# A change to a kernel

A Trainium2 kernel in Tile for eight cores. Each change is traced through the code before it is run; then its result is given, and at the end why.

## The inputs

From the reference program:

~~~python
kernel_name = 'mk_conv_preact_d1_conv_nchw256_269d1e'
_drawn_inputs = setup_float32
def setup_float32(seed: int = 0):
    np.random.seed(seed)
    _w = jnp.asarray
    def _rec_inputs():
        import jax
        import jax.numpy as jnp
        _gk = jax.random.key(0)
        x = -0.0003957 + 1 * jax.random.normal(jax.random.fold_in(_gk, 1), (16, 256, 56, 56), jnp.float32)
        return x
    x = _rec_inputs()
    def _L0_conv_setup():
        import jax, jax.numpy as jnp
        import numpy as np
        from jax import lax
        key = jax.random.key(0)
        k1, k2, k3 = jax.random.split(key, 3)
        N, Cin, H, W = (16, 256, 56, 56)
        K, Cout, ks = (4, 256, 3)
        x = jax.random.normal(k1, (N, Cin, H, W), dtype=jnp.float32)
        weight = jax.random.normal(k2, (K, Cout, Cin, ks, ks), dtype=jnp.float32)
        att_w = jax.random.normal(k3, (K, Cin), dtype=jnp.float32) * 0.02
        att_b = jnp.zeros((K,), dtype=jnp.float32)
        return {'x': x, 'weight': weight, 'att_w': att_w, 'att_b': att_b}
    _L0_conv_all = _L0_conv_setup()
    _L0_conv_in = {k: v for k, v in _L0_conv_all.items() if k in ('weight', 'att_w', 'att_b', )}
    del _L0_conv_all
    return {
        "x": x,
        "L0_conv_weight": _L0_conv_in["weight"],
        "L0_conv_att_w": _L0_conv_in["att_w"],
        "L0_conv_att_b": _L0_conv_in["att_b"],
    }
def setup_float32(seed=0):
    import zlib
    import numpy as np
    out = dict(_drawn_inputs(seed))
    spreads = {'L0_conv_att_b': (0.0, 0.319)}
    factors = {'L0_conv_att_w': 21.764}
    for name, (base, spread) in spreads.items():
        noise = np.random.default_rng([zlib.crc32(name.encode()), seed]).standard_normal(out[name].shape)
        drawn = base * np.exp(spread * noise) if base else spread * noise
        out[name] = jnp.asarray(drawn.astype(out[name].dtype))
    for name, factor in factors.items():
        out[name] = (out[name] * factor).astype(out[name].dtype)
    return out
def setup_inputs():
    return {k: jnp.asarray(v).astype(jnp.bfloat16) for k, v in setup_float32(0).items()}
~~~

## The kernel

This version passes the check below.

~~~python
import concourse.bass as bass
from concourse import mybir
from concourse.libnrt import PhysicalAddress, logical_to_physical_core_id, get_dma_mask_from_physical
BF = mybir.dt.bfloat16
F32 = mybir.dt.float32
ADD = mybir.AluOpType.add
SUB = mybir.AluOpType.subtract
MUL = mybir.AluOpType.mult
ACTF = mybir.ActivationFunctionType
POOL = mybir.EngineType.Pool
SP = mybir.EngineType.SP
PE = mybir.EngineType.PE
ACT = mybir.EngineType.Activation
DVE = mybir.EngineType.DVE
P = 128
NI = 2
HW = 56
MAXRP = 7
PITCH = 60
BLOCKS = [[7, 7, 7, 7], [7, 7, 7, 4, 3]]
RING = 5
NV = 3
EPS = 1e-5
def input_shard_spec():
    return {"x": (("core_a", "core_b", "hbm"), None, None, None)}
def kernel(tc, ins, outs):
    nc = tc.nc
    out = outs[0]
    x_d, w_d, aw_d, ab_d = ins["x"], ins["L0_conv_weight"], ins["L0_conv_att_w"], ins["L0_conv_att_b"]
    blocks = []
    for i in range(NI):
        r = 0
        for n in BLOCKS[i]:
            blocks.append((i, r, n))
            r += n
    steps = [(bi, c) for bi in range(len(blocks)) for c in range(2)]
    nsteps = len(steps)
    with (
        tc.sbuf_pool(name="const", bufs=1) as cp,
        tc.sbuf_pool(name="work", bufs=2) as wp,
        tc.psum_pool(name="ps", bufs=4) as pp,
    ):
        X = [cp.tile([P, 2, HW * HW], BF, name=f"x{i}") for i in range(NI)]
        W = [[cp.tile([P, 4, 128 * 9], BF, name=f"w{c}{h}") for h in range(2)] for c in range(2)]
        V = [cp.tile([P, 2, 4, MAXRP, PITCH], BF, name=f"v{i}") for i in range(NV)]
        U = [cp.tile([P, 2, 3, 2, 4, 128], BF, name=f"u{i}") for i in range(NI)]
        D = [cp.tile([P, 4, 128], BF, name=f"d{i}") for i in range(NI)]
        LAND = [cp.tile([P, 7, 2 * MAXRP * HW], BF, name=f"land{i}") for i in range(RING)]
        n2 = HW * HW // 2
        def load_x(i):
            for q in range(2):
                for h in (1, 0):
                    nc.sync.dma_start(
                        out=X[i][:, h, q * n2:(q + 1) * n2],
                        in_=x_d[i, h * 128:(h + 1) * 128, q * 28:(q + 1) * 28, :].rearrange("c h w -> c (h w)"),
                    )
        def load_w(c):
            for h in range(2):
                for k in range(4):
                    nc.sync.dma_start(
                        out=W[c][h][:, k, :],
                        in_=w_d[k, c * 128:(c + 1) * 128, h * 128:(h + 1) * 128, :, :].rearrange("o i a b -> o (i a b)"),
                    )
        with tc.manual_schedule(engines={SP}):
            load_x(0)
            load_w(0)
            load_w(1)
            load_x(1)
        aw = cp.tile([4, 256], BF, name="aw")
        nc.gpsimd.dma_start(out=aw[:], in_=aw_d[:, :])
        ab = cp.tile([1, 4], BF, name="ab")
        nc.gpsimd.dma_start(out=ab[:], in_=ab_d[:].rearrange("(o k) -> o k", o=1))
        ones = cp.tile([P, P], F32, name="ones")
        nc.vector.memset(ones[:], 1.0)
        dummy = cp.tile([P, 1], F32, name="dummy")
        nc.scalar.activation(out=dummy[:], in_=ones[:, 0:1], func=ACTF.Sigmoid)
        ident = cp.tile([P, P], BF, name="ident")
        nc.gpsimd.memset(ident[:], 0.0)
        nc.gpsimd.affine_select(out=ident[:], in_=ident[:], pattern=[[-1, P]], compare_op=mybir.AluOpType.not_equal,
                                fill=1.0, base=0, channel_multiplier=1)
        gmat = cp.tile([P, P], F32, name="gmat")
        nc.gpsimd.memset(gmat[:], 0.125)
        g3 = gmat[:].rearrange("p (g e) -> p g e", e=8)
        nc.gpsimd.affine_select(out=g3, in_=g3, pattern=[[-8, 16], [0, 8]], compare_op=mybir.AluOpType.is_ge,
                                fill=0.0, base=0, channel_multiplier=1)
        nc.gpsimd.affine_select(out=g3, in_=g3, pattern=[[8, 16], [0, 8]], compare_op=mybir.AluOpType.is_ge,
                                fill=0.0, base=7, channel_multiplier=-1)
        mhalf = cp.tile([P, 2], F32, name="mhalf")
        nc.gpsimd.memset(mhalf[:], -0.5)
        for v in V:
            v4 = v[:].rearrange("p h v r w -> p (h v r) w")
            nc.gpsimd.memset(v4[:, :, 0:2], 0.0)
            nc.gpsimd.memset(v4[:, :, 58:60], 0.0)
        awT = cp.tile([P, 2, 4], F32, name="awT")
        abf = cp.tile([1, 4], F32, name="abf")
        def att_consts():
            pst = pp.tile([P, 2, 512], F32, tag="ps", name="pst")
            for h in range(2):
                nc.tensor.matmul(pst[:, 0, h * 4:(h + 1) * 4], lhsT=aw[:, h * 128:(h + 1) * 128], rhs=ident[0:4, 0:4],
                                 start=True, stop=True)
            nc.vector.tensor_copy(out=awT[:].rearrange("p h k -> p (h k)"), in_=pst[:, 0, 0:8])
            nc.vector.tensor_copy(out=abf[:], in_=ab[:])
        S = {}
        def stat_tiles(i):
            S[i] = dict(
                st6=cp.tile([P, 2, 7, 6], F32, name=f"st6_{i}"), mv=cp.tile([P, 2, 2], F32, name=f"mv{i}"),
                me=cp.tile([P, 2, 2], F32, name=f"me{i}"), g=cp.tile([P, 2, 2], F32, name=f"g{i}"),
                var=cp.tile([P, 2], F32, name=f"var{i}"), sc=cp.tile([P, 2], F32, name=f"sc{i}"),
                bi=cp.tile([P, 2], F32, name=f"bi{i}"), pd=cp.tile([P, 2], F32, name=f"pd{i}"),
                pob=cp.tile([P, 2, P], F32, name=f"pob{i}"), att=cp.tile([P, 4], F32, name=f"att{i}"),
            )
        def stat(i, h, q):
            nc.vector.bn_stats(out=S[i]["st6"][:, h, q, :], in_=X[i][:, h, q * 448:(q + 1) * 448])
        def stat_end(i, h):
            t = S[i]
            mv, me = t["mv"], t["me"]
            nc.vector.bn_aggr(out=mv[:, h, :], in_=t["st6"][:, h, :, :].rearrange("p a b -> p (a b)"))
            nc.vector.tensor_copy(out=me[:, 0, h:h + 1], in_=mv[:, h, 0:1])
            nc.vector.scalar_tensor_tensor(out=me[:, 1, h:h + 1], in0=mv[:, h, 0:1], scalar=mv[:, h, 0:1], in1=mv[:, h, 1:2],
                                           op0=MUL, op1=ADD)
        def stat_act(i, h):
            acc = cp.tile([P, 2, 2], F32, name=f"acc{i}{h}")
            for q in range(2):
                junk = wp.tile([P, n2], BF, name="junk", bufs=1)
                nc.scalar.activation(out=junk[:], in_=X[i][:, h, q * n2:(q + 1) * n2], func=ACTF.Copy, scale=1.0 / (HW * HW),
                                     accum_out=acc[:, 0, q:q + 1])
                junk = wp.tile([P, n2], BF, name="junk", bufs=1)
                nc.scalar.activation(out=junk[:], in_=X[i][:, h, q * n2:(q + 1) * n2], func=ACTF.Square, scale=1.0 / HW,
                                     accum_out=acc[:, 1, q:q + 1])
            nc.vector.tensor_tensor(out=S[i]["me"][:, :, h], in0=acc[:, :, 0], in1=acc[:, :, 1], op=ADD)
        def norm_a(i):
            t = S[i]
            me, g, var = t["me"], t["g"], t["var"]
            psg = pp.tile([P, 2, 512], F32, tag="ps", name="psg")
            nc.tensor.matmul(psg[:, 0, 0:4], lhsT=gmat[:], rhs=me[:].rearrange("p a b -> p (a b)"), start=True, stop=True)
            nc.vector.tensor_copy(out=g[:].rearrange("p a b -> p (a b)"), in_=psg[:, 0, 0:4])
            nc.vector.tensor_tensor(out=var[:], in0=g[:, 0, :], in1=g[:, 0, :], op=MUL)
            nc.vector.tensor_tensor(out=var[:], in0=g[:, 1, :], in1=var[:], op=SUB)
            nc.vector.tensor_scalar(out=var[:], in0=var[:], scalar1=0.0, scalar2=EPS, op0=mybir.AluOpType.max, op1=ADD)
            nc.gpsimd.tensor_tensor(out=t["sc"][:], in0=var[:], in1=mhalf[:], op=mybir.AluOpType.pow)
            nc.vector.tensor_tensor(out=t["pd"][:], in0=me[:, 0, :], in1=g[:, 0, :], op=SUB)
        def norm_b(i):
            t = S[i]
            sc = t["sc"]
            for h in range(2):
                nc.vector.tensor_scalar(out=t["pob"][:, h, :], in0=ones[:], scalar1=t["pd"][:, h:h + 1], scalar2=sc[:, h:h + 1],
                                        op0=MUL, op1=MUL)
            nc.vector.scalar_tensor_tensor(out=t["bi"][:], in0=t["g"][:, 0, :], scalar=-1.0, in1=sc[:], op0=MUL, op1=MUL)
            psa = pp.tile([P, 2, 512], F32, tag="ps", name="psa")
            nc.tensor.matmul(psa[:, 0, 0:4], lhsT=ones[0:1, :], rhs=abf[:], start=True, stop=False)
            for h in range(2):
                nc.tensor.matmul(psa[:, 0, 0:4], lhsT=t["pob"][:, h, :], rhs=awT[:, h, :], start=False, stop=(h == 1))
            nc.scalar.activation(out=t["att"][:], in_=psa[:, 0, 0:4], func=ACTF.Sigmoid)
        def norm_c(i):
            for k in range(4):
                nc.vector.tensor_scalar(out=D[i][:, k, :], in0=ident[:], scalar1=S[i]["att"][:, k:k + 1], scalar2=0.5,
                                        op0=MUL, op1=MUL)
        def agg(i, c, kw):
            ps = pp.tile([P, 2, 512], F32, tag="ps", name="psw")
            for h in range(2):
                wv = W[c][h][:].rearrange("p k (i t) -> p k i t", t=9)
                for kh in range(3):
                    for k in range(4):
                        nc.tensor.matmul(ps[:, h, kh * 128:(kh + 1) * 128], lhsT=wv[:, k, :, kh * 3 + kw], rhs=D[i][:, k, :],
                                         start=(k == 0), stop=(k == 3))
            c0 = wp.tile([P, 2, 128], F32, name="c0")
            nc.scalar.copy(out=c0[:], in_=ps[:, :, 0:128])
            pg = ps[:, :, 0:384].rearrange("p h (g o) -> p h g o", g=3)
            for h in range(2):
                nc.scalar.mul(out=U[i][:, h, kw, c, 0:4:3, :], in_=pg[:, h, 0:3:2, :], mul=2.0)
            s = wp.tile([P, 2, 128], F32, name="s")
            nc.vector.tensor_tensor(out=s[:], in0=c0[:], in1=ps[:, :, 256:384], op=ADD)
            nc.vector.tensor_tensor(out=U[i][:, :, kw, c, 1, :], in0=s[:], in1=ps[:, :, 128:256], op=ADD)
            nc.vector.tensor_tensor(out=U[i][:, :, kw, c, 2, :], in0=s[:], in1=ps[:, :, 128:256], op=SUB)
        def xform(bi):
            i, rp0, n = blocks[bi]
            v = V[bi % NV]
            xn = wp.tile([P, 2, 2 * MAXRP + 2, HW], BF, name="xn")
            lo = 1 if rp0 == 0 else 0
            hi = 2 * n + 1 if 2 * (rp0 + n) == HW else 2 * n + 2
            if lo:
                nc.vector.memset(xn[:, :, 0, :], 0.0)
            if hi < 2 * n + 2:
                nc.vector.memset(xn[:, :, hi, :], 0.0)
            a = (2 * rp0 - 1 + lo) * HW
            for h in range(2):
                nc.vector.tensor_scalar(out=xn[:, h, lo:hi, :].rearrange("p r w -> p (r w)"),
                                        in0=X[i][:, h, a:a + (hi - lo) * HW],
                                        scalar1=S[i]["sc"][:, h:h + 1], scalar2=S[i]["bi"][:, h:h + 1], op0=MUL, op1=ADD)
            def d(j):
                return xn[:, :, j:j + 2 * n - 1:2, :]
            def o(j):
                return v[:, :, j, 0:n, 2:58]
            nc.vector.tensor_tensor(out=o(1), in0=d(1), in1=d(2), op=ADD)
            nc.vector.tensor_tensor(out=o(2), in0=d(2), in1=d(1), op=SUB)
            nc.vector.tensor_tensor(out=o(0), in0=d(0), in1=d(2), op=SUB)
            nc.vector.tensor_tensor(out=o(3), in0=d(3), in1=d(1), op=SUB)
        def conv(bi, c):
            i, rp0, rp = blocks[bi]
            v = V[bi % NV]
            n = rp * HW
            psb = pp.tile([P, 2, 512], F32, tag="ps", name="psb")
            psa = pp.tile([P, 2, 512], F32, tag="ps", name="psa2")
            for ps, slot, j in ((psb, 0, 1), (psb, 1, 2), (psa, 0, 0), (psa, 1, 3)):
                for q, (kw, h) in enumerate((kw, h) for kw in range(3) for h in range(2)):
                    nc.tensor.matmul(ps[:, slot, 0:n], lhsT=U[i][:, h, kw, c, j, :], rhs=v[:, h, j, 0:rp, 1 + kw:57 + kw],
                                     start=(q == 0), stop=(q == 5))
            m = MAXRP * HW
            a12 = wp.tile([P, 2, m], BF, name="a12")
            nc.scalar.copy(out=a12[:, :, 0:n], in_=psb[:, :, 0:n])
            a03 = wp.tile([P, 2, m], BF, name="a03")
            nc.scalar.copy(out=a03[:, :, 0:n], in_=psa[:, :, 0:n])
            tu = wp.tile([P, 2, m], BF, name="tu")
            nc.vector.tensor_tensor(out=tu[:, 0, 0:n], in0=a12[:, 0, 0:n], in1=a12[:, 1, 0:n], op=ADD)
            nc.vector.tensor_tensor(out=tu[:, 1, 0:n], in0=a12[:, 0, 0:n], in1=a12[:, 1, 0:n], op=SUB)
            r = wp.tile([P, 2, m], BF, name="r")
            nc.vector.tensor_tensor(out=r[:, :, 0:n], in0=tu[:, :, 0:n], in1=a03[:, :, 0:n], op=ADD)
            y = wp.tile([P, MAXRP, 2, HW], BF, name="y", bufs=4)
            yv = y[:, 0:rp].rearrange("p r e w -> p e r w")
            xv = X[i][:, c, 2 * rp0 * HW:2 * (rp0 + rp) * HW].rearrange("p (r e w) -> p e r w", r=rp, e=2)
            rv = r[:, :, 0:n].rearrange("p e (r w) -> p e r w", r=rp)
            nc.vector.tensor_tensor(out=yv, in0=rv, in1=xv, op=ADD)
            return y
        last_store = {}
        def ship(cc, s, y):
            bi, c = steps[s]
            i, rp0, rp = blocks[bi]
            e = 2 * rp * HW
            buf = LAND[s % RING][:, :, 0:e]
            ysrc = y[:, 0:rp].rearrange("p r e w -> p (r e w)")
            for arm in tc.SwitchCoreId([POOL, SP], n=128):
                rank = arm.logical % 8
                base = arm.logical - rank
                phys = [logical_to_physical_core_id(base + r, arm.node_id_4) for r in range(8)]
                if rank == 0:
                    if s >= RING:
                        for r in range(1, 8):
                            pa = PhysicalAddress.from_phys(phys[r], node_id=arm.node_id_4)
                            m = get_dma_mask_from_physical(phys[0], phys[r])
                            cc.remote_sem_update(cc.sems[nsteps + s], pid=pa.pnc, routing_id=pa.rid,
                                                 dma_engine_mask=m & -m, release=[LAND[s % RING][:]])
                    n = sum(bin(get_dma_mask_from_physical(phys[r], phys[0])).count("1") for r in range(1, 8))
                    cc.wait_inc(cc.sems[s], n, acquire=[buf])
                    o = out[:, c * 128:(c + 1) * 128, 2 * rp0:2 * (rp0 + rp), :].rearrange("n c h w -> c n (h w)")
                    nc.sync.dma_start(out=o[:, i, :], in_=ysrc)
                    nc.sync.dma_start(out=o[:, 2 + i:16:2, :], in_=buf)
                else:
                    pa = PhysicalAddress.from_phys(phys[0], node_id=arm.node_id_4)
                    m = get_dma_mask_from_physical(phys[rank], phys[0])
                    if s >= RING:
                        cc.wait_inc(cc.sems[nsteps + s], 1, acquire_for_writing=[LAND[s % RING][:]], block_collective=True)
                    cc.remote_dma(buf[:, rank - 1, :], ysrc, remote_sem=cc.sems[s],
                                  pid=pa.pnc, routing_id=pa.rid, dma_engine_mask=m)
        with (
            tc.collective(replica_groups=[list(range(8))], shared_outs=[t[:] for t in LAND], sems=2 * nsteps) as cc,
            tc.manual_schedule(engines={PE, ACT, DVE}),
        ):
            stat_tiles(0)
            stat_tiles(1)
            for q in range(7):
                stat(0, 0, q)
            stat_end(0, 0)
            stat_act(0, 1)
            att_consts()
            norm_a(0)
            norm_b(0)
            norm_c(0)
            xform(0)
            for kw in range(3):
                agg(0, 0, kw)
            s = 0
            y = conv(0, 0)
            ship(cc, 0, y)
            for kw in range(3):
                agg(0, 1, kw)
            xform(1)
            for s in range(1, nsteps):
                bi, c = steps[s]
                y = conv(bi, c)
                ship(cc, s, y)
                if c == 0 and bi + 1 < len(blocks):
                    if bi + 1 == 4 or bi > 0:
                        xform(bi + 1)
                if 1 <= s < 5:
                    for q in range(4 * (s - 1), min(14, 4 * s)):
                        stat(1, q // 7, q % 7)
                    if s == 4:
                        stat_end(1, 0)
                        stat_end(1, 1)
                if s == 5:
                    norm_a(1)
                    norm_b(1)
                    norm_c(1)
                if s in (5, 6, 7):
                    if s == 5:
                        agg(1, 0, 0)
                    if s == 6:
                        agg(1, 0, 1)
                        agg(1, 0, 2)
                    if s == 7:
                        for kw in range(3):
                            agg(1, 1, kw)
~~~

## The check

Each version is built for the chip and then run in the instruction-level simulator with its race detector on. The run must end, and the outputs must be finite and agree with the reference within bounds. A version can fail by a data race, a semaphore race, a deadlock, NaN or inf, wrong values, a read of memory that it has not written, or a refusal by the build. The simulator fills memory that was never written with NaN and refuses most reads of bytes that still belong to an earlier tile. Tile gives a tile its slot at its first write; tiles of one tag take their slots in the order in which the code first writes them, while other ready work may be reordered; a deadlock over slots is found when the kernel is built.

## Change 1, to the kernel above

~~~diff
--- before.py
+++ after.py
@@ -1,4 +1,4 @@
-import concourse.bass as bass
+from contextlib import ExitStack
 from concourse import mybir
 from concourse.libnrt import PhysicalAddress, logical_to_physical_core_id, get_dma_mask_from_physical
 BF = mybir.dt.bfloat16
@@ -18,7 +18,7 @@
 MAXRP = 7
 PITCH = 60
 BLOCKS = [[7, 7, 7, 7], [7, 7, 7, 4, 3]]
-RING = 5
+NL = 6
 NV = 3
 EPS = 1e-5
 def input_shard_spec():
@@ -39,28 +39,42 @@
         tc.sbuf_pool(name="const", bufs=1) as cp,
         tc.sbuf_pool(name="work", bufs=2) as wp,
         tc.psum_pool(name="ps", bufs=4) as pp,
+        ExitStack() as es,
     ):
         X = [cp.tile([P, 2, HW * HW], BF, name=f"x{i}") for i in range(NI)]
-        W = [[cp.tile([P, 4, 128 * 9], BF, name=f"w{c}{h}") for h in range(2)] for c in range(2)]
+        W = [cp.tile([P, 2, 4, 128 * 9], BF, name=f"w{c}") for c in range(2)]
         V = [cp.tile([P, 2, 4, MAXRP, PITCH], BF, name=f"v{i}") for i in range(NV)]
         U = [cp.tile([P, 2, 3, 2, 4, 128], BF, name=f"u{i}") for i in range(NI)]
         D = [cp.tile([P, 4, 128], BF, name=f"d{i}") for i in range(NI)]
-        LAND = [cp.tile([P, 7, 2 * MAXRP * HW], BF, name=f"land{i}") for i in range(RING)]
-        n2 = HW * HW // 2
+        LAND = [cp.tile([P, 7, 2 * MAXRP * HW], BF, name=f"land{i}") for i in range(NL)]
+        def landing(t, pattern):
+            return t[:].rearrange(pattern)[:, 0:7 * 2 * MAXRP * HW].rearrange("p (r e) -> p r e", r=7)
+        own = [t[:] for t in LAND]
+        freed = [landing(X[0], "p h e -> p (h e)"), landing(U[0], "p h k c j o -> p (h k c j o)"),
+                 landing(W[0], "p h k e -> p (h k e)"), landing(W[1], "p h k e -> p (h k e)")]
+        slots = own + own[0:2] + freed + own[2:6] + own[0:2]
+        grants = {6: (own[0:1], 2), 7: (own[1:2], 3), 8: (freed[0:2], 7), 10: (freed[2:4], 8), 12: (own[2:6], 9),
+                  16: (own[0:2], 10)}
+        gsem = {st: nsteps + j for j, st in enumerate(grants)}
+        lsem = nsteps + len(grants)
+        NQ = 4
+        nq = HW * HW // NQ
         def load_x(i):
-            for q in range(2):
-                for h in (1, 0):
+            for q in range(NQ):
+                for h in ((0, 1) if q < 3 else (1, 0)):
                     nc.sync.dma_start(
-                        out=X[i][:, h, q * n2:(q + 1) * n2],
-                        in_=x_d[i, h * 128:(h + 1) * 128, q * 28:(q + 1) * 28, :].rearrange("c h w -> c (h w)"),
+                        out=X[i][:, h, q * nq:(q + 1) * nq],
+                        in_=x_d[i, h * 128:(h + 1) * 128, q * 14:(q + 1) * 14, :].rearrange("c h w -> c (h w)"),
                     )
         def load_w(c):
             for h in range(2):
                 for k in range(4):
                     nc.sync.dma_start(
-                        out=W[c][h][:, k, :],
+                        out=W[c][:, h, k, :],
                         in_=w_d[k, c * 128:(c + 1) * 128, h * 128:(h + 1) * 128, :, :].rearrange("o i a b -> o (i a b)"),
                     )
+        cc = es.enter_context(tc.collective(replica_groups=[list(range(8))], shared_outs=[t[:] for t in (*LAND, *W, X[0], U[0])],
+                                            sems=lsem + 1))
         with tc.manual_schedule(engines={SP}):
             load_x(0)
             load_w(0)
@@ -103,31 +117,44 @@
         S = {}
         def stat_tiles(i):
             S[i] = dict(
-                st6=cp.tile([P, 2, 7, 6], F32, name=f"st6_{i}"), mv=cp.tile([P, 2, 2], F32, name=f"mv{i}"),
+                st6=cp.tile([P, 2, 8, 6], F32, name=f"st6_{i}"), mv=cp.tile([P, 2, 2], F32, name=f"mv{i}"),
                 me=cp.tile([P, 2, 2], F32, name=f"me{i}"), g=cp.tile([P, 2, 2], F32, name=f"g{i}"),
                 var=cp.tile([P, 2], F32, name=f"var{i}"), sc=cp.tile([P, 2], F32, name=f"sc{i}"),
                 bi=cp.tile([P, 2], F32, name=f"bi{i}"), pd=cp.tile([P, 2], F32, name=f"pd{i}"),
                 pob=cp.tile([P, 2, P], F32, name=f"pob{i}"), att=cp.tile([P, 4], F32, name=f"att{i}"),
             )
-        def stat(i, h, q):
-            nc.vector.bn_stats(out=S[i]["st6"][:, h, q, :], in_=X[i][:, h, q * 448:(q + 1) * 448])
-        def stat_end(i, h):
+        def stat(i, h, q, n):
+            nc.vector.bn_stats(out=S[i]["st6"][:, h, q, :], in_=X[i][:, h, q * n:(q + 1) * n])
+        def stat_end(i, h, n):
             t = S[i]
             mv, me = t["mv"], t["me"]
-            nc.vector.bn_aggr(out=mv[:, h, :], in_=t["st6"][:, h, :, :].rearrange("p a b -> p (a b)"))
+            nc.vector.bn_aggr(out=mv[:, h, :], in_=t["st6"][:, h, 0:n, :].rearrange("p a b -> p (a b)"))
             nc.vector.tensor_copy(out=me[:, 0, h:h + 1], in_=mv[:, h, 0:1])
             nc.vector.scalar_tensor_tensor(out=me[:, 1, h:h + 1], in0=mv[:, h, 0:1], scalar=mv[:, h, 0:1], in1=mv[:, h, 1:2],
                                            op0=MUL, op1=ADD)
-        def stat_act(i, h):
-            acc = cp.tile([P, 2, 2], F32, name=f"acc{i}{h}")
-            for q in range(2):
-                junk = wp.tile([P, n2], BF, name="junk", bufs=1)
-                nc.scalar.activation(out=junk[:], in_=X[i][:, h, q * n2:(q + 1) * n2], func=ACTF.Copy, scale=1.0 / (HW * HW),
-                                     accum_out=acc[:, 0, q:q + 1])
-                junk = wp.tile([P, n2], BF, name="junk", bufs=1)
-                nc.scalar.activation(out=junk[:], in_=X[i][:, h, q * n2:(q + 1) * n2], func=ACTF.Square, scale=1.0 / HW,
-                                     accum_out=acc[:, 1, q:q + 1])
-            nc.vector.tensor_tensor(out=S[i]["me"][:, :, h], in0=acc[:, :, 0], in1=acc[:, :, 1], op=ADD)
+        def stats_first():
+            t = S[0]
+            acc = cp.tile([P, 2, NQ], F32, name="acc")
+            for q in range(NQ - 1):
+                xq = X[0][:, 1, q * nq:(q + 1) * nq]
+                junk = wp.tile([P, nq], BF, name="junk", bufs=1)
+                nc.scalar.activation(out=junk[:], in_=xq, func=ACTF.Copy, scale=1.0 / (HW * HW), accum_out=acc[:, 0, q:q + 1])
+                junk = wp.tile([P, nq], BF, name="junk", bufs=1)
+                nc.scalar.activation(out=junk[:], in_=xq, func=ACTF.Square, scale=1.0 / HW, accum_out=acc[:, 1, q:q + 1])
+            h = nq // 2
+            for q in range(6):
+                stat(0, 0, q, h)
+            for q in range(6, 8):
+                stat(0, 1, q, h)
+            mv = t["mv"]
+            nc.vector.bn_aggr(out=mv[:, 1, :], in_=t["st6"][:, 1, 6:8, :].rearrange("p a b -> p (a b)"))
+            nc.vector.scalar_tensor_tensor(out=mv[:, 1, 1:2], in0=mv[:, 1, 0:1], scalar=mv[:, 1, 0:1], in1=mv[:, 1, 1:2],
+                                           op0=MUL, op1=ADD)
+            nc.vector.tensor_scalar(out=acc[:, :, 3], in0=mv[:, 1, :], scalar1=1.0 / NQ, scalar2=None, op0=MUL)
+            for q in range(6, 8):
+                stat(0, 0, q, h)
+            stat_end(0, 0, 8)
+            nc.vector.tensor_reduce(out=t["me"][:, :, 1:2], in_=acc[:], axis=mybir.AxisListType.X, op=ADD)
         def norm_a(i):
             t = S[i]
             me, g, var = t["me"], t["g"], t["var"]
@@ -155,23 +182,25 @@
             for k in range(4):
                 nc.vector.tensor_scalar(out=D[i][:, k, :], in0=ident[:], scalar1=S[i]["att"][:, k:k + 1], scalar2=0.5,
                                         op0=MUL, op1=MUL)
-        def agg(i, c, kw):
+        def agg(i, c, t):
             ps = pp.tile([P, 2, 512], F32, tag="ps", name="psw")
-            for h in range(2):
-                wv = W[c][h][:].rearrange("p k (i t) -> p k i t", t=9)
+            for q in range(2):
+                h, kw = divmod(2 * t + q, 3)
+                wv = W[c][:, h].rearrange("p k (i t) -> p k i t", t=9)
                 for kh in range(3):
                     for k in range(4):
-                        nc.tensor.matmul(ps[:, h, kh * 128:(kh + 1) * 128], lhsT=wv[:, k, :, kh * 3 + kw], rhs=D[i][:, k, :],
+                        nc.tensor.matmul(ps[:, q, kh * 128:(kh + 1) * 128], lhsT=wv[:, k, :, kh * 3 + kw], rhs=D[i][:, k, :],
                                          start=(k == 0), stop=(k == 3))
+            u = U[i][:].rearrange("p h k c j o -> p (h k) c j o")[:, 2 * t:2 * t + 2, c]
             c0 = wp.tile([P, 2, 128], F32, name="c0")
             nc.scalar.copy(out=c0[:], in_=ps[:, :, 0:128])
             pg = ps[:, :, 0:384].rearrange("p h (g o) -> p h g o", g=3)
-            for h in range(2):
-                nc.scalar.mul(out=U[i][:, h, kw, c, 0:4:3, :], in_=pg[:, h, 0:3:2, :], mul=2.0)
+            for q in range(2):
+                nc.scalar.mul(out=u[:, q, 0:4:3, :], in_=pg[:, q, 0:3:2, :], mul=2.0)
             s = wp.tile([P, 2, 128], F32, name="s")
             nc.vector.tensor_tensor(out=s[:], in0=c0[:], in1=ps[:, :, 256:384], op=ADD)
-            nc.vector.tensor_tensor(out=U[i][:, :, kw, c, 1, :], in0=s[:], in1=ps[:, :, 128:256], op=ADD)
-            nc.vector.tensor_tensor(out=U[i][:, :, kw, c, 2, :], in0=s[:], in1=ps[:, :, 128:256], op=SUB)
+            nc.vector.tensor_tensor(out=u[:, :, 1, :], in0=s[:], in1=ps[:, :, 128:256], op=ADD)
+            nc.vector.tensor_tensor(out=u[:, :, 2, :], in0=s[:], in1=ps[:, :, 128:256], op=SUB)
         def xform(bi):
             i, rp0, n = blocks[bi]
             v = V[bi % NV]
@@ -184,9 +213,13 @@
                 nc.vector.memset(xn[:, :, hi, :], 0.0)
             a = (2 * rp0 - 1 + lo) * HW
             for h in range(2):
-                nc.vector.tensor_scalar(out=xn[:, h, lo:hi, :].rearrange("p r w -> p (r w)"),
-                                        in0=X[i][:, h, a:a + (hi - lo) * HW],
-                                        scalar1=S[i]["sc"][:, h:h + 1], scalar2=S[i]["bi"][:, h:h + 1], op0=MUL, op1=ADD)
+                xo = xn[:, h, lo:hi, :].rearrange("p r w -> p (r w)")
+                xi = X[i][:, h, a:a + (hi - lo) * HW]
+                sc, bb = S[i]["sc"][:, h:h + 1], S[i]["bi"][:, h:h + 1]
+                if bi == 0 and h == 0:
+                    nc.vector.tensor_scalar(out=xo, in0=xi, scalar1=sc, scalar2=bb, op0=MUL, op1=ADD)
+                else:
+                    nc.scalar.activation(out=xo, in_=xi, func=ACTF.Identity, scale=sc, bias=bb)
             def d(j):
                 return xn[:, :, j:j + 2 * n - 1:2, :]
             def o(j):
@@ -202,7 +235,7 @@
             psb = pp.tile([P, 2, 512], F32, tag="ps", name="psb")
             psa = pp.tile([P, 2, 512], F32, tag="ps", name="psa2")
             for ps, slot, j in ((psb, 0, 1), (psb, 1, 2), (psa, 0, 0), (psa, 1, 3)):
-                for q, (kw, h) in enumerate((kw, h) for kw in range(3) for h in range(2)):
+                for q, (kw, h) in enumerate((kw, h) for h in range(2) for kw in range(3)):
                     nc.tensor.matmul(ps[:, slot, 0:n], lhsT=U[i][:, h, kw, c, j, :], rhs=v[:, h, j, 0:rp, 1 + kw:57 + kw],
                                      start=(q == 0), stop=(q == 5))
             m = MAXRP * HW
@@ -222,81 +255,75 @@
             nc.vector.tensor_tensor(out=yv, in0=rv, in1=xv, op=ADD)
             return y
         last_store = {}
-        def ship(cc, s, y):
+        def ship(s, y):
             bi, c = steps[s]
             i, rp0, rp = blocks[bi]
-            e = 2 * rp * HW
-            buf = LAND[s % RING][:, :, 0:e]
+            buf = slots[s][:, :, 0:2 * rp * HW]
             ysrc = y[:, 0:rp].rearrange("p r e w -> p (r e w)")
             for arm in tc.SwitchCoreId([POOL, SP], n=128):
                 rank = arm.logical % 8
                 base = arm.logical - rank
                 phys = [logical_to_physical_core_id(base + r, arm.node_id_4) for r in range(8)]
                 if rank == 0:
-                    if s >= RING:
-                        for r in range(1, 8):
-                            pa = PhysicalAddress.from_phys(phys[r], node_id=arm.node_id_4)
-                            m = get_dma_mask_from_physical(phys[0], phys[r])
-                            cc.remote_sem_update(cc.sems[nsteps + s], pid=pa.pnc, routing_id=pa.rid,
-                                                 dma_engine_mask=m & -m, release=[LAND[s % RING][:]])
                     n = sum(bin(get_dma_mask_from_physical(phys[r], phys[0])).count("1") for r in range(1, 8))
                     cc.wait_inc(cc.sems[s], n, acquire=[buf])
                     o = out[:, c * 128:(c + 1) * 128, 2 * rp0:2 * (rp0 + rp), :].rearrange("n c h w -> c n (h w)")
                     nc.sync.dma_start(out=o[:, i, :], in_=ysrc)
                     nc.sync.dma_start(out=o[:, 2 + i:16:2, :], in_=buf)
+                    for st, (bufs, after) in grants.items():
+                        if after == s:
+                            for r in range(1, 8):
+                                pa = PhysicalAddress.from_phys(phys[r], node_id=arm.node_id_4)
+                                m = get_dma_mask_from_physical(phys[0], phys[r])
+                                cc.remote_sem_update(cc.sems[gsem[st]], pid=pa.pnc, routing_id=pa.rid, dma_engine_mask=m & -m,
+                                                     release=bufs, local_sem=cc.sems[lsem])
+                    if s == nsteps - 1:
+                        cc.wait_inc(cc.sems[lsem], 7 * len(grants), block_collective=True)
                 else:
                     pa = PhysicalAddress.from_phys(phys[0], node_id=arm.node_id_4)
                     m = get_dma_mask_from_physical(phys[rank], phys[0])
-                    if s >= RING:
-                        cc.wait_inc(cc.sems[nsteps + s], 1, acquire_for_writing=[LAND[s % RING][:]], block_collective=True)
+                    if s in grants:
+                        cc.wait_inc(cc.sems[gsem[s]], 1, acquire_for_writing=grants[s][0], block_collective=True)
                     cc.remote_dma(buf[:, rank - 1, :], ysrc, remote_sem=cc.sems[s],
                                   pid=pa.pnc, routing_id=pa.rid, dma_engine_mask=m)
-        with (
-            tc.collective(replica_groups=[list(range(8))], shared_outs=[t[:] for t in LAND], sems=2 * nsteps) as cc,
-            tc.manual_schedule(engines={PE, ACT, DVE}),
-        ):
+        with tc.manual_schedule(engines={PE, ACT, DVE}):
             stat_tiles(0)
             stat_tiles(1)
-            for q in range(7):
-                stat(0, 0, q)
-            stat_end(0, 0)
-            stat_act(0, 1)
+            stats_first()
             att_consts()
             norm_a(0)
             norm_b(0)
             norm_c(0)
-            xform(0)
-            for kw in range(3):
-                agg(0, 0, kw)
-            s = 0
-            y = conv(0, 0)
-            ship(cc, 0, y)
-            for kw in range(3):
-                agg(0, 1, kw)
-            xform(1)
+            for t in range(3):
+                agg(0, 0, t)
+                if t == 0:
+                    xform(0)
+            ship(0, conv(0, 0))
+            for t in range(3):
+                agg(0, 1, t)
             for s in range(1, nsteps):
                 bi, c = steps[s]
                 y = conv(bi, c)
-                ship(cc, s, y)
-                if c == 0 and bi + 1 < len(blocks):
-                    if bi + 1 == 4 or bi > 0:
-                        xform(bi + 1)
-                if 1 <= s < 5:
-                    for q in range(4 * (s - 1), min(14, 4 * s)):
-                        stat(1, q // 7, q % 7)
-                    if s == 4:
-                        stat_end(1, 0)
-                        stat_end(1, 1)
+                ship(s, y)
+                if s <= 5:
+                    for q in range(3 * (s - 1), min(14, 3 * s)):
+                        stat(1, q // 7, q % 7, 448)
+                if c == 1 and bi + 1 < len(blocks) and bi < 3:
+                    xform(bi + 1)
                 if s == 5:
+                    stat_end(1, 0, 7)
+                    stat_end(1, 1, 7)
                     norm_a(1)
+                if s == 6:
                     norm_b(1)
                     norm_c(1)
-                if s in (5, 6, 7):
-                    if s == 5:
-                        agg(1, 0, 0)
-                    if s == 6:
-                        agg(1, 0, 1)
-                        agg(1, 0, 2)
-                    if s == 7:
-                        for kw in range(3):
-                            agg(1, 1, kw)
+                    xform(4)
+                if s == 7:
+                    for t in range(3):
+                        agg(1, 0, t)
+                if s == 8:
+                    for t in range(3):
+                        agg(1, 1, t)
+                    xform(5)
+                if s > 8 and c == 0 and bi + 1 < len(blocks):
+                    xform(bi + 1)
~~~

### Trace

1. The diff in order.
- `bass` import becomes `ExitStack`; `RING = 5` becomes `NL = 6`.
- `W` becomes two tiles `[P, 2, 4, 1152]`. `slots`, `grants`, `gsem` and `lsem` are added, so X[0], U[0], W[0] and W[1] become landing buffers.
- X loads come in quarters. The collective opens before the loads, with `lsem + 1` semaphores.
- `st6` gets 8 groups; `stats_first` replaces `stat_act`.
- `agg` is indexed by t over flattened (h, kw).
- `xform` moves most normalisation to ScalarE; `conv` runs h outside kw.
- `ship` grants buffers after listed steps and counts `local_sem`.
- The main loop moves `xform`, `stat`, `norm_b`, `norm_c` and `agg` calls.

2. Imports and scope. Does anything still use `bass.`? No printed line does. `es` is entered last in the `with`, so the collective closes before the pools. This closes.

3. Sizes of views. A landing view takes 7 × 784 = 5488 elements. X[0] has 6272, U[0] has 2·3·2·4·128 = 6144, each W has 9216. All hold it.

4. Space, in bytes per partition.
- Large tiles: X 25088, W 36864, V 20160, U 24576, D 2048, LAND 6 × 10976 = 65856, together 174592.
- Small constants, padded to 32 bytes: 512+32+512+32+256+512+32+32+32+32 = 1984. The `S` tiles are 1664 × 2 = 3328.
- Work: xn 7168, c0 2048, s 2048, a12, a03, tu and r 3136 each, y 6272, junk 1568, together 31648.
- The sum is 211552, against about 208 KiB = 212992 by the Trainium skill's SBUF page. It fits, by about 1,200 bytes.

5. Statistics of image 0. nq = 784, h = 392. Half 0 runs groups 0..7 of 392, covering 3136. Half 1 on ScalarE covers quarters 0..2 into `acc[:, :, 0..2]`; groups 6 and 7 cover 2352..3135. `bn_aggr` over `6:8` reads only written groups, and E[x²] is formed in `mv[:, 1, 1]`. Scaling by 1/4 into `acc[:, :, 3]` gives the last quarter's share, since Copy is scaled by 1/3136 and Square by (1/56)². `tensor_reduce` over four columns fills `me[:, :, 1:2]`; `stat_end(0, 0, 8)` fills `me[:, :, 0]`. The values agree with the old ones.

6. `agg`. t=0 gives (0,0),(0,1); t=1 gives (0,2),(1,0); t=2 gives (1,1),(1,2). The view `(h k)` at `2t:2t+2` names the same pairs. Does the start flag disturb neighbouring groups? Each group of four k matmuls finishes before the next starts in the bank, and the Trainium skill's PSUM page says clearing removes bits, not data. The q index picks the bank. All of U[i] for c is written after three trips.

7. `xform` timing. At s=1, 3, 5 it builds blocks 1, 2, 3; at s=6 block 4 after `norm_b(1)`; at s=8 block 5; at s=10, 12, 14 blocks 6, 7, 8. Each comes before conv step 2·bi. V slots: block 4 takes V[1], last read at s=3; block 5 takes V[2], last read at s=5; block 6 takes V[0], last read at s=7. `stat(1, ...)` runs 0..13 across s=1..5, and `stat_end(1, ·, 7)` follows. This holds.

8. Semaphore counts. `gsem` uses 18..23, `lsem` is 24, 25 in all. Each grant sends seven updates; `m & -m` is one engine, so each sender waits for 1 on its own semaphore. Rank 0 waits for 7 × 6 = 42 at s=17. Could a sender's wait starve? Grants for 6, 7, 8, 10, 12, 16 leave after 2, 3, 7, 8, 9, 10, all needing only earlier steps. No cycle shows.

9. Which bytes does each grant give away, and is anything local still to read them?
- Grants 6 and 7: own[0], own[1], stored in steps 0 and 1. Closed by the release following those stores.
- Grant 12: own[2:6], stored at 2..5, released at 9. Grant 16: own[0:2], stored again at 6 and 7, released at 10. Both close.
- Grant 8: X[0] and U[0], released in `ship(7)`. Last reads are the matmuls and the residual add of conv(3, 1), written before `ship(7)`; no later `xform` touches image 0. Closed.
- Grant 10: `(freed[2:4], 8)`, that is W[0] and W[1], sent inside `ship(8)`.

10. Does any W read come after `ship(8)`? The loop does `y = conv(bi, c)`, `ship(s, y)`, then `if s == 8: for t in range(3): agg(1, 1, t)`. `agg(1, 1, t)` reads `W[1][:, h]` as `lhsT`, 24 matmuls a trip, 72 in all. They are written after the `remote_sem_update` whose `release=bufs` names W[1]. W[0] is done: `agg(1, 0, ·)` ran at s=7. So the release can cover the W[1] reads for image 0 but not those for image 1.

11. Is there another edge before the remote write? slots[11] = W[1]. On ranks 1 to 7, s=11 is not in `grants`, so `remote_dma` into `slots[11]` rests on the grant-10 wait taken at s=10, plus that rank's own conv(5, 1). That conv depends on the rank's own U[1], not on rank 0's. Grant 12, sent inside `ship(9)`, is waited on only at s=12. `wait_inc(cc.sems[11], n, acquire=[buf])` orders rank 0's later reads, not the earlier matmuls. Nothing from rank 0's `agg(1, 1)` reaches the sender.

12. Do similar pace and work save it? Rank 0 normally ends those matmuls well before another core finishes step 11, so the values may come out right. Yet the architecture page of the Trainium skill says engines meet only through semaphores, and here none joins rank 0's PE reads to the seven incoming writes. The accesses overlap in bytes: h=0 and h=1 of W[1] span 0..9215, and the landing covers 0..5487.

13. Weighing. Space, statistics, indices and counts hold. The fault is the W[1] grant sent before its last reader: seven remote writes at step 11 are unordered with rank 0's `agg(1, 1)` matmuls. The absence of the edge is the same on every schedule; stale or mixed weights are only possible, so a data race is the expected first report.

Verdict before the run: it fails with a data race (chance of passing: 10 in 100).

### Result

The version failed with a data race.

~~~text
concourse.bass_interp.WorkerRaceCondition: Worker process crashed during simulation: 1 (exit code 1)
Worker 1 raised bass_rust.RaceCondition: Multi-core race on w1_106: prior op issued by core 0, current op issued by core 1 (detected on core 0)
WRITE(w1_106) without proper synchronization with prior op READ(w1_106) which is core 0 PE instruction #877, but this WRITE is only synchronized with core 0 PE instructions through #822.
Prior Instruction I-6356 :  PE Ldweights wait:S[DMAHOSTGEN0_88]>=48 in=[dt.bfloat16@w1_106_set:[[9216, 128], [9, 128]]] tile_size=(128, 128) tile_position=(0, 0)  layer=timed_kernel
Current Instruction I-4093 :  PL RemoteDMAHostgenTriggerAnt wait:S[monotonic_255]>=R[Pool_monotonic_255_cnt] out=[dt.bfloat16@w1_106_set:[[9216, 128], [1, 784]]] in=[dt.bfloat16@y_4083_set:[[784, 128], [1, 784]]] local_sem_update=SyncUpdate(sync_type='semaphore', id=126, ant_name='DMAHOSTGEN0_88', update_mode='sem-add-imm', update_value=16, update_reg=None) dma_engine_masks=[65535] alu_ops=[0] n_srcs=[1] n_dsts=[1] dst_core_ids=[4] dst_routing_ids=[0] dst_write_sems=[112] dst_write_sem_names=['collective_11_88'] src_core_ids=[256] src_read_sems=[256] src_read_sem_names=['']  layer=timed_kernel
Prior Instruction Traceback:
File "kernel.py", line 326, in kernel
agg(1, 1, t)
File "kernel.py", line 192, in agg
nc.tensor.matmul(ps[:, q, kh * 128:(kh + 1) * 128], lhsT=wv[:, k, :, kh * 3 + kw], rhs=D[i][:, k, :],
Current Instruction Traceback:
File "kernel.py", line 307, in kernel
ship(s, y)
File "kernel.py", line 287, in ship
cc.remote_dma(buf[:, rank - 1, :], ysrc, remote_sem=cc.sems[s],
~~~

## Trying a fix

Step 10 found it: PE instruction #877 is an `agg(1, 1, t)` read of `w1_106` on core 0, synchronized only through #822, and core 1's write at `collective_11_88` is step 11's send. The W grant must follow those reads; `ship(9)` is the first that does.

~~~diff
--- before.py
+++ after.py
@@ -54,5 +54,5 @@
                  landing(W[0], "p h k e -> p (h k e)"), landing(W[1], "p h k e -> p (h k e)")]
         slots = own + own[0:2] + freed + own[2:6] + own[0:2]
-        grants = {6: (own[0:1], 2), 7: (own[1:2], 3), 8: (freed[0:2], 7), 10: (freed[2:4], 8), 12: (own[2:6], 9),
+        grants = {6: (own[0:1], 2), 7: (own[1:2], 3), 8: (freed[0:2], 7), 10: (freed[2:4], 9), 12: (own[2:6], 9),
                   16: (own[0:2], 10)}
         gsem = {st: nsteps + j for j, st in enumerate(grants)}
~~~

The release in `ship(9)` comes after all `agg(1, 1, t)` calls, so it covers every read of W[1]. `ship(9)` needs only the sends through step 9, which rest on grant 8, so no cycle forms with the wait at step 10. The count stays 7 × 6 = 42, and space is unchanged. The remaining risk is a later fault that the race hid, such as the closing `lsem` wait, which the failed run may not have reached. Chance of passing: 84 in 100.

The patched version passed the check.

The run confirms that the later release orders the W[1] reads before the incoming writes, and that no further fault shows in the simulator; it was not run on a chip. The patch cures the fault. It gives up the earlier release of W[0], which `agg(1, 0, t)` last reads at s=7. Placing the `agg(1, 1, t)` calls before `ship(8)` is another place to mend, which no run tested. In the forecast, "which rest on grant 8" leaves out that steps 6 and 7 rest on grants 6 and 7.

## Why change 1 failed

The deciding rule is in the code's order: `release=bufs` covers only accesses already written in the program, so a grant has to stand after the last local access to the old contents of its buffers, unless another edge orders that access before the remote writes. Before the change W was no landing buffer: `shared_outs` named only the `LAND` tiles, so no remote write met the weights.

The missing order is in the program, not only in the checker: the SBUF page of the Trainium skill keeps DMA and engine ports apart, and its architecture page says engines synchronize only through semaphores, so landing bytes could replace weights that are still to be loaded. How often that would happen is not run. On a chip this is a real hazard, harmful if a sender runs ahead, not something to which only the checker objects.

The trace in hindsight. Steps 9 to 11 decided it, and they hold; the patched version's pass bears them out.

Step 12 is wrong in its unit: 0..9215 and 0..5487 count two-byte elements of a partition, not bytes; the overlap it states holds.

The build's acceptance bears out that the tiles fit, and the pass of the patched version settles the counts of step 8 for the simulator.

To carry over. When a buffer is granted to remote writers after a given step, check that every local access to its old contents, including calls placed after `ship` in the same loop trip, is written before the release or ordered before the remote writes in another way.
